# A change to a kernel

A Trainium2 kernel in raw Bass. Each change is traced through the code before it is run; then its result is given, and at the end why.

## The inputs

From the reference program:

~~~python
kernel_name = 'mk_flamingo_gated_d2_seqx_r4_2cfd16'
~~~

The reference program's inputs, by name, type and shape:

~~~text
x: float32 [4, 512, 512]
ctx_1024: float32 [4, 512, 256]
g_xattn: float32 [2]
g_ffn: float32 [2]
L0_xattn_Wq: float32 [128, 256]
L0_xattn_bq: float32 [128]
L0_xattn_Wk: float32 [128, 256]
L0_xattn_bk: float32 [128]
L0_ffn_Wg: float32 [8, 512, 512]
L0_ffn_Wu: float32 [8, 512, 512]
L0_ffn_Wd: float32 [8, 512, 512]
L0_ffn_Ga: float32 [2, 512, 64]
L0_ffn_Gb: float32 [2, 64, 512]
L0_ffn_Ua: float32 [2, 512, 64]
L0_ffn_Ub: float32 [2, 64, 512]
L0_ffn_Da: float32 [2, 512, 64]
L0_ffn_Db: float32 [2, 64, 512]
L0_ffn_Wr: float32 [512, 8]
L0_ffn_temperature: float32 [1]
L1_xattn_Wq: float32 [512, 512]
L1_xattn_bq: float32 [512]
L1_xattn_Wk: float32 [256, 512]
L1_xattn_bk: float32 [512]
L1_xattn_Wv: float32 [256, 512]
L1_xattn_bv: float32 [512]
L1_xattn_Wkv_dca: float32 [256, 1024]
L1_xattn_bkv_dca: float32 [1024]
L1_xattn_qn_w: float32 [32]
L1_xattn_qn_b: float32 [32]
L1_xattn_kn_w: float32 [32]
L1_xattn_kn_b: float32 [32]
L1_xattn_kn_dca_w: float32 [32]
L1_xattn_kn_dca_b: float32 [32]
L1_xattn_Wo: float32 [512, 512]
L1_xattn_bo: float32 [512]
L1_ffn_rms_weight: float32 [512]
L1_ffn_router_w: float32 [512, 8]
L1_ffn_w_gate: float32 [8, 512, 256]
L1_ffn_w_up: float32 [8, 512, 256]
L1_ffn_w_down: float32 [8, 256, 512]
L1_ffn_sw_gate: float32 [512, 256]
L1_ffn_sw_up: float32 [512, 256]
L1_ffn_sw_down: float32 [256, 512]
~~~

## The kernel

This version passes the check below. Parts that the changes do not touch are left out, as marked.

~~~python
import concourse.bass as bass
from concourse import mybir
from contextlib import ExitStack
LOWER = 0.5 - 0.28768207245178085
CENTER = 0.36787944117144233
class Queue:
    def __init__(self, name):
        self.name, self.items, self.count = name, [], 0
    def op(self, fn, *waits, inc=True):
        self.items.append((fn, waits, (self.name, 1) if inc else None))
        self.count += inc
        return (self.name, self.count)
    def replay(self, eng, sems):
        seen = {}
        for fn, waits, inc in self.items:
            for name, value in waits:
                if value > seen.get(name, 0):
                    eng.wait_ge(sems[name], value)
                    seen[name] = value
            ins = fn(eng) if fn else None
            if inc:
                ins.then_inc(sems[inc[0]], inc[1])
class Turns:
    def __init__(self, places):
        self.places, self.at, self.free, self.held = places, 0, [()] * len(places), [False] * len(places)
    def take(self):
        i = next(j % len(self.places) for j in range(self.at, self.at + len(self.places))
                 if not self.held[j % len(self.places)])
        self.at = i + 1
        self.held[i] = True
        return i, self.places[i], self.free[i]
    def release(self, i, *tokens):
        self.free[i], self.held[i] = tokens, False
def flamingo(nc, a, out):
    f32, f32r = mybir.dt.float32, mybir.dt.float32r
    ALU, ACT, X_ = mybir.AluOpType, mybir.ActivationFunctionType, mybir.AxisListType.X
    P = 128
    SCALE = 32.0 ** -0.5
    pe, act, dve, pool, sp = (Queue(n) for n in ("pe", "act", "dve", "pool", "sp"))
    streams = {}
    def dma(dst, src, stream, *waits):
        sp.items.append((lambda e: e.dma_start(dst, src), waits, (stream, 16)))
        streams[stream] = streams.get(stream, 0) + 16
        return (stream, streams[stream])
    keep = ExitStack()
    def tensors(stack):
        return lambda name, shape, dt=f32: stack.enter_context(nc.sbuf_tensor(name, shape, dt))
    sb = tensors(keep)
    PS = keep.enter_context(nc.psum_tensor("PS", [P, 8, 512], f32))
    X = sb("X", [P, 16, 512])
    ident = sb("ident", [P, P])
    TG = sb("TG", [P, 4])
    graw = sb("graw", [P, 4])
    tinv = sb("tinv", [P, 2])
    RANK = sb("RANK", [P, 8])
    mhalf = sb("mhalf", [P, 64])
    WT = sb("WT", [P, 16, 8])
    st = sb("st", [P, 16, 6])
    mv = sb("mv", [P, 16, 2])
    vv = sb("vv", [P, 64])
    yy = sb("yy", [P, 64])
    tt_ = sb("tt_", [P, 64])
    rw, rs = [], []
    def barrier():
        for q in (pe, act, dve, pool, sp):
            q.items.append((None, tuple((o.name, o.count) for o in (pe, act, dve, pool) if o is not q), None))
    dma(graw[:, :], a["g"], "ld_c")
    cl = dma(tinv[:, 0:1], a["temp"], "ld_c")
    t = pool.op(lambda e: e.memset(ident[:, :], 0.0))
    t_id = pool.op(lambda e: e.affine_select(out=ident[:, :], in_=ident[:, :], compare_op=ALU.not_equal, fill=1.0,
                                             base=0, pattern=[[-1, P]], channel_multiplier=1), t)
    t_mh = pool.op(lambda e: e.memset(mhalf[:, :], -0.5))
    for i in range(8):
        t_rank = dve.op(lambda e, i=i: e.memset(RANK[:, i:i + 1], 8.0 - i))
    t_tg = act.op(lambda e: e.activation(TG[:, :], graw[:, :], ACT.Tanh), cl)
    t_ti = dve.op(lambda e: e.reciprocal(tinv[:, 1:2], tinv[:, 0:1]), cl)
    dve.items.append((None, (t_tg,), None))
    factors = Turns(list(range(4)))
    def rsqrt(var, eps, n, *waits, q=pool):
        i, _, free = factors.take()
        v, y, w = (x[:, 16 * i:16 * i + n] for x in (vv, yy, tt_))
        t = q.op(lambda e: e.tensor_scalar(v, var, eps, None, ALU.add), *waits)
        t = q.op(lambda e: e.tensor_tensor(y, v, mhalf[:, 0:n], ALU.pow), t, *free)
        t = q.op(lambda e: e.tensor_tensor(w, y, y, ALU.mult), t)
        t = q.op(lambda e: e.tensor_tensor(w, w, v, ALU.mult), t)
        t = q.op(lambda e: e.tensor_scalar(w, w, -0.5, 1.5, ALU.mult, ALU.add), t)
        return i, y, q.op(lambda e: e.tensor_tensor(y, y, w, ALU.mult), t)
    def rsqrt_of(src, scale, eps, n, q, t):
        i, _, free = factors.take()
        v, y, w = (x[:, 16 * i:16 * i + n] for x in (vv, yy, tt_))
        t = dve.op(lambda e: e.tensor_scalar(v, src, scale, eps, ALU.mult, ALU.add), t, *free)
        t = pool.op(lambda e: e.tensor_tensor(y, v, mhalf[:, 0:n], ALU.pow), t)
        if q is dve:
            for _ in range(2):
                yield
        t = q.op(lambda e: e.tensor_tensor(w, y, y, ALU.mult), t)
        t = q.op(lambda e: e.tensor_tensor(w, w, v, ALU.mult), t)
        t = q.op(lambda e: e.tensor_scalar(w, w, -0.5, 1.5, ALU.mult, ALU.add), t)
        return i, y, q.op(lambda e: e.tensor_tensor(y, y, w, ALU.mult), t)
    def row_stats(ts, *waits):
        for i in ts:
            s = dve.op(lambda e, i=i: e.bn_stats(st[:, i, :], X[:, i, :]), *waits)
        for i in ts:
            s = dve.op(lambda e, i=i: e.bn_aggr(mv[:, i, :], st[:, i, :]), s)
        return s
    def transpose4(src, banks, *waits):
        i, bank, free = banks.take()
        def fn(e):
            for c in range(4):
                last = e.transpose(PS[:, bank, c * P:(c + 1) * P], src(c), ident[:, :])
            return last
        return i, bank, pe.op(fn, *waits, *free)
    def mm3(e, out_, a_, b_, start, stop):
        e.matmul(out_, a_[0], b_[0], start=start, stop=False)
        e.matmul(out_, a_[0], b_[1], start=False, stop=False)
        return e.matmul(out_, a_[1], b_[0], start=False, stop=stop)
    def both(pair, *index):
        return tuple(x[index] for x in pair)
    def pair_of(sb, name, shape):
        return tuple(sb(name + h, shape, f32r) for h in "hl")
    ALL = slice(None)
    def split(dst, src, q, *waits):
        th = act.op(lambda e: e.activation(dst[0], src, ACT.Copy), *waits)
        return th, q.op(lambda e: e.tensor_tensor(dst[1], src, dst[0].bitcast(f32), ALU.subtract), th)
    def row_tools(sb, tag, NW, wide):
        WK_ = [sb(f"wrk{tag}{i}", [P, 512]) for i in range(NW)]
        gsum = [sb(f"gsum{tag}{i}", [P, 4, 16]) for i in range(4)]
        rows, stats = Turns(WK_), Turns(gsum)
        def head_norm(src, t, dst, *free, wide=wide):
            s3 = src[:, :].rearrange("p (h d) -> p h d", d=32)
            gi, gs, gfree = stats.take()
            def b32(v):
                return v.unsqueeze(2).to_broadcast([P, 16, 32])
            t = dve.op(lambda e: e.tensor_reduce(gs[:, 0, :], s3, axis=X_, op=ALU.add), t, *gfree)
            t = dve.op(lambda e: e.tensor_scalar(gs[:, 1, :], gs[:, 0, :], 1.0 / 32, None, ALU.mult), t)
            t = wide.op(lambda e: e.tensor_tensor(s3, s3, b32(gs[:, 1, :]), ALU.subtract), t)
            yield
            if wide is pool:
                yield
            i, sq, fr = rows.take()
# ... lines 141 to 144 left out
            rows.release(i, t)
            iq, y, t = yield from rsqrt_of(gs[:, 2, :], 1.0 / 32, 1e-6, 16, wide, t)
            if wide is pool:
                yield
            t = wide.op(lambda e: e.tensor_tensor(dst.rearrange("p (h d) -> p h d", d=32), s3, b32(y), ALU.mult),
                       t, *free)
            stats.release(gi, t)
            factors.release(iq, t)
            return t
        return rows, head_norm
    def rounds(*gens):
        gens = list(gens)
        while gens:
            gens = [g for g in gens if next(g, "done") != "done"]
    Kd = nc.dram_tensor("Kd", (4, 4, 2, P, 512), f32, kind="Internal").ap()
    Vd = nc.dram_tensor("Vd", (4, 512, 512), f32, kind="Internal").ap()
# ... lines 161 to 163 left out
    sb = tensors(ph)
    wqT, wkT = pair_of(sb, "wqT", [P, 2, P]), pair_of(sb, "wkT", [P, 2, P])
    bqk = sb("bqk", [P, 2])
    CT = [sb("CTa", [P, 2, 512])] * 2
    qT = [pair_of(sb, "qTa", [P, 512])] * 2
    kT = [pair_of(sb, "kTa", [P, 512])] * 2
    CY = [pair_of(sb, f"CY{i}", [P, 2, 768]) for i in range(2)]
    AT = [sb(f"ATa{i}", [P, 4, 512]) for i in range(2)]
    ATT = pair_of(sb, "ATTa", [P, 4, 512])
    XN = [sb(f"XNa{i}", [P, 512]) for i in range(2)]
    XT = pair_of(sb, "XTa", [P, 4, 512])
# ... lines 175 to 179 left out
    def load_ct(b):
        for c in range(2):
            ct_loaded[b] = dma(CT[0][:, c, :], a["ctxT"][b, c * P:(c + 1) * P, :], "ld_ct", *used_ct[0])
    def split_ct(b):
        s_ = b % 2
        for lo, to, n in ((0, 0, 512), (384, 512, 112), (496, 752, 16)):
            th, tl = split(both(CY[s_], ALL, ALL, slice(to, to + n)), CT[0][:, :, lo:lo + n], dve, ct_loaded[b],
                           *cy_used[s_], *cy_free[s_], *t_zero)
        used_ct[0] = (tl,)
        cy_ready[b] = (th, tl)
        if b < 3:
            load_ct(b + 1)
# ... lines 192 to 210 left out
    for c in CY:
        for x in c:
            t_zero.append(pool.op(lambda e, x=x: e.memset(x[:, :, 624:752].bitcast(f32), 0.0)))
    split_ct(0)
    w_free = []
# ... lines 216 to 219 left out
    def stats():
        for g in range(4):
            for i in range(4 * g, 4 * g + 4):
                t = row_stats([i], xl[i | 3])
                if i % 2:
                    yield
            sl = slice(4 * g, 4 * g + 4)
            i, y, r = rsqrt(mv[:, sl, 1], 1e-5, 4, t, t_mh)
            r = pool.op(lambda e, y=y, sl=sl: e.tensor_scalar(rstd0[:, sl], y, 1.0, None, ALU.mult), r)
            factors.release(i, r)
            r = pool.op(lambda e, sl=sl: e.tensor_tensor(nmr[:, sl], mv[:, sl, 0], rstd0[:, sl], ALU.mult), r)
            first[g] = pool.op(lambda e, sl=sl: e.tensor_scalar(nmr[:, sl], nmr[:, sl], -1.0, None, ALU.mult), r)
            yield
    def l0_front(b):
        s_, made = b % 2, []
        for j, (w, dst) in enumerate(((wqT, qT[s_]), (wkT, kT[s_]))):
            i, bank, free = banks.take()
            def fn(e, w=w, bank=bank):
                for c in range(2):
                    last = mm3(e, PS[:, bank, :], both(w, ALL, c), both(CY[s_], ALL, c, slice(0, 512)), c == 0, c == 1)
                return last
            made.append((i, bank, pe.op(fn, *w_split, *cy_ready[b], *free)))
# ... lines 242 to 253 left out
        for m in range(6):
# ... lines 255 to 260 left out
            if 1 <= m < 5:
# ... lines 262 to 264 left out
                t = dve.op(lambda e, k=k, bank=bank: e.tensor_reduce(
                    mx[:, 0, k:k + 1], PS[:, bank, :], axis=X_, op=ALU.max), t)
                t = dve.op(lambda e, k=k: e.tensor_scalar(mx[:, 1, k:k + 1], mx[:, 0, k:k + 1], -1.0, None, ALU.mult), t)
                done[n] = act.op(lambda e, k=k, n=n, bank=bank: e.activation(
                    AT[s_][:, n, :], PS[:, bank, :], ACT.Exp, bias=mx[:, 1, k:k + 1],
                    accum_out=sm[:, 0, k:k + 1]), t, *used_at[s_])
                banks.release(i, done[n])
            if m < 4:
                i, bank, free = banks.take()
                got[m] = i, bank, pe.op(lambda e, n=m, bank=bank: mm3(
                    e, PS[:, bank, :], both(qT[s_], ALL, slice(n * P, (n + 1) * P)), both(kT[s_], ALL), True, True),
                    th, tl, *free)
                used_qk[0] = (got[m][2],)
            yield
        l0_tok[b] = at
    def l0_back(b):
        s_ = b % 2
        tats, txt = [], []
        def normal(n):
            k = b * 4 + n
            return act.op(lambda e, k=k, n=n: e.activation(
                XN[n % 2][:, :], X[:, k, :], ACT.Identity, bias=nmr[:, k:k + 1], scale=rstd0[:, k:k + 1]),
                first[b], *xn_free[n % 2])
        def row(n, xn):
            i, bank, t = transpose4(lambda c: XN[n % 2][:, c * P:(c + 1) * P], banks, xn, t_id)
            xn_free[n % 2] = (t,)
            def drain():
                txt.extend(split(both(XT, ALL, ALL, slice(n * P, (n + 1) * P)),
                                 PS[:, bank, :].rearrange("p (c t) -> p c t", c=4), dve, t, *att_free[0]))
                banks.release(i, *txt[-2:])
            return drain
        def weights(c):
            i, bank, t = transpose4(lambda n: AT[s_][:, n, c * P:(c + 1) * P], banks, l0_tok[b])
            used_at[s_] = (t,)
            def drain():
                tats.extend(split(both(ATT, ALL, c), PS[:, bank, :], dve, t, *att_free[0]))
                banks.release(i, *tats[-2:])
            return drain
# ... lines 303 to 311 left out
            drain()
        while b not in l0_tok:
            yield
        for c in range(4):
            drain = weights(c)
            yield
            drain()
        yield
        for n in range(4):
            k = b * 4 + n
            i, bank, free = banks.take()
            for h in range(2):
                def fn(e, h=h, n=n, bank=bank):
                    for c in (2 * h, 2 * h + 1):
                        last = mm3(e, PS[:, bank, :], both(XT, ALL, c, slice(n * P, (n + 1) * P)),
                                   both(ATT, ALL, c), c == 0, c == 3)
                    return last
                t = pe.op(fn, *txt, *tats, *free)
                if n == 3 and h:
                    att_free[0] = (t,)
                yield
            x_ = dve.op(lambda e, k=k, bank=bank: e.scalar_tensor_tensor(
                X[:, k, :], PS[:, bank, :], TG[:, 0:1], X[:, k, :], ALU.mult, ALU.add), t, t_tg)
            banks.release(i, x_)
    KN = [sb("KN", [P, 4, 512])] * 2
    VO = [sb(f"VO{i}", [P, 512]) for i in range(2)]
    KH = [sb(f"KH{i}", [P, 512], f32r) for i in range(2)]
    KL = [sb(f"KL{i}", [P, 512], f32r) for i in range(2)]
    rows, head_norm = row_tools(sb, "a", 7, dve)
    Kb = Turns([6, 7])
    kn_free, vo_free, kh_free = [()], [(), ()], [(), ()]
    def keys_values(b):
        s_ = b % 2
        def key_tile(n):
            i, bank, free = Kb.take()
            t = project_tile(n, WK, WKd, bank, free)
            wi, wk, fr = rows.take()
            bias = bk3 if n == 3 else bk
            yield
            t = dve.op(lambda e: e.tensor_tensor(wk[:, :], PS[:, bank, :], bias[:, :], ALU.add), t, wl1, *fr)
            Kb.release(i, t)
            kn_t[n] = yield from head_norm(wk, t, KN[s_][:, n, :], *kn_free[0])
            rows.release(wi, kn_t[n])
        def value_tile(n):
            i, bank, free = Kb.take()
            t = project_tile(n, WV, WVd, bank, free)
            vo, bias = VO[n % 2], bv3 if n == 3 else bv
            yield
            t = dve.op(lambda e: e.tensor_tensor(vo[:, :], PS[:, bank, :], bias[:, :], ALU.add), t, wl1, *vo_free[n % 2])
            Kb.release(i, t)
            vo_free[n % 2] = (dma(Vd[b, n * P:(n + 1) * P, :], vo[:, :], f"st_v{n % 2}", t),)
            yield
        def project_tile(n, w, wd, bank, free):
            prods = [(w, n * P if n < 3 else 512, c) for c in range(2)]
            if n == 3:
                prods += [(wd, 640, c) for c in range(2)]
            def fn(e):
                for j, (w_, o, c) in enumerate(prods):
                    last = mm3(e, PS[:, bank, :], both(CY[s_], ALL, c, slice(o, o + P)), both(w_, ALL, c),
                               j == 0, j == len(prods) - 1)
                return last
            t = pe.op(fn, *w_free, *cy_ready[b], *free)
            cy_free[s_] = (t,)
            return t
        def key_group(g):
# ... lines 377 to 387 left out
            yield
            tl = pool.op(lambda e: e.tensor_tensor(
                kl[:, :], wk[:, :], kh[:, :].bitcast(f32), ALU.subtract), th, *kh_free[g % 2])
            rows.release(wi, tl)
            dma(Kd[b, g, 0], kh[:, :].bitcast(f32), f"st_k{g % 2}", th)
            kh_free[g % 2] = (dma(Kd[b, g, 1], kl[:, :].bitcast(f32), f"st_k{g % 2}", tl),)
            yield
        kn_t = [None] * 4
        for tile in (key_tile, value_tile):
            for n in range(4):
                active.append(tile(n))
                yield
        kv_done.append(b)
        while None in kn_t:
            yield
        for g in range(4):
# ... lines 404 to 406 left out
    def l0_all():
        for b in range(4):
            gens = [l0_back(b)] + ([l0_front(0)] if b == 0 else [])
            if b < 3:
                while b - 1 not in kv_done and b >= 1:
                    gens[:] = [g for g in gens if next(g, "done") != "done"]
                    yield
# ... lines 414 to 421 left out
    def kv_all():
        for b in range(4):
            while b not in cy_ready:
                yield
            for _ in keys_values(b):
                active[:] = [x for x in active if next(x, "done") != "done"]
                yield
        while active:
            active[:] = [x for x in active if next(x, "done") != "done"]
            yield
# ... lines 432 to 435 left out
    def router_top2(sc, mask, k, m_, *waits):
        sh = [P, 16, 8]
        def bc(v):
            return v[:, :].unsqueeze(2).to_broadcast(sh)
        rk = RANK[:, :].unsqueeze(1).to_broadcast(sh)
        t = waits
        for r in range(2):
            t = dve.op(lambda e: e.tensor_reduce(m_[:, :], sc[:, :, :], axis=X_, op=ALU.max), *t)
            t = dve.op(lambda e: e.tensor_tensor(k[:, :, :], sc[:, :, :], bc(m_), ALU.is_equal), t)
            t = dve.op(lambda e: e.tensor_tensor(k[:, :, :], k[:, :, :], rk, ALU.mult), t, t_rank)
            t = dve.op(lambda e: e.tensor_reduce(m_[:, :], k[:, :, :], axis=X_, op=ALU.max), t)
            t = dve.op(lambda e: e.tensor_tensor(k[:, :, :], k[:, :, :], bc(m_), ALU.is_equal), t)
            if r == 0:
                t = dve.op(lambda e: e.tensor_copy(mask[:, :, :], k[:, :, :]), t)
                t = (dve.op(lambda e: e.scalar_tensor_tensor(
                    sc[:, :, :], k[:, :, :], -10.0, sc[:, :, :], ALU.mult, ALU.add), t),)
            else:
                t = dve.op(lambda e: e.tensor_tensor(mask[:, :, :], mask[:, :, :], k[:, :, :], ALU.add), t)
        return t
    def moe(L, F, experts, n_router, weigh, scaled, lora):
        ph = ExitStack()
        sb = tensors(ph)
        NF = F // P
        rw[:] = [sb(f"rw{L}{i}", [P, 16, 8]) for i in range(6)]
        rs[:] = [sb(f"rs{L}{i}", [P, 16]) for i in range(4)]
        SCL, OFF = (sb(f"{n}{L}", [P, 16]) for n in ("SCL", "OFF"))
        HH = sb(f"HH{L}", [P, 4, 2048], f32r)
        HL = sb(f"HL{L}", [P, 4, 2048], f32r)
        W = {"g": [sb(f"Wg{L}{h}", [P, 4, F], f32r) for h in "hl"],
             "u": [sb(f"Wu{L}{h}", [P, 4, F], f32r) for h in "hl"],
             "d": [sb(f"Wd{L}{h}", [P, NF, 512], f32r) for h in "hl"]}
        STG = [sb(f"STG{L}{i}", [P, 4 * F]) for i in range(2)]
        SG = sb(f"SG{L}", [P, NF, 512])
        MT = [sb(f"MT{L}{i}", [P, 512]) for i in range(2)]
        MH = sb(f"MH{L}", [P, NF, 512], f32r)
        ML = sb(f"ML{L}", [P, NF, 512], f32r)
        RB = sb(f"RB{L}", [P, 4, 16], f32r)
        LG = sb(f"LG{L}", [P, 16, 8])
        RR = sb(f"RR{L}", [P, 4, 8])
        if scaled:
            rmsw = sb(f"rmsw{L}", [P, 4])
            rl = dma(rmsw[:, :], a["rmsw"], f"ld_r{L}")
        if lora:
            LA = sb(f"LA{L}", [64, 512])
            LB = sb(f"LB{L}", [64, 512])
        banks = Turns(list(range(8)))
        rl = dma(RR[:, :, :], a[f"router{L}"].rearrange("(c p) e -> p c e", p=P), f"ld_r{L}")
        slot_free = {"g": (), "u": (), "d": ()}
        ready = {}
        stage_free = [(), ()]
        lora_free = [()]
        nst = [0]
        def prep(e_, which):
            if e_ >= len(experts):
                return
            s_ = nst[0] % 2
            nst[0] += 1
            stg = STG[s_]
            src = experts[e_][which]
            cols = F if which in "gu" else 512
            t = dma(stg[:, :].rearrange("p (c f) -> p c f", f=cols), src.rearrange("(c p) f -> p c f", p=P),
                    f"ld_s{L}{s_}", *stage_free[s_])
            if lora and e_ < 2:
                dma(LA[:, :], a[f"lora_{which}a"][e_], f"ld_l{L}", *lora_free[0])
                tl = dma(LB[:, :], a[f"lora_{which}b"][e_], f"ld_l{L}", *lora_free[0])
                for c in range(4):
                    i, bank, free = banks.take()
                    tm = pe.op(lambda e, c=c, bank=bank: e.matmul(
                        PS[:, bank, :], LA[:, c * P:(c + 1) * P], LB[:, :], start=True, stop=True), tl, *free)
                    td = dve.op(lambda e, c=c, bank=bank, stg=stg: e.tensor_tensor(
                        stg[:, c * 512:(c + 1) * 512], PS[:, bank, :], stg[:, c * 512:(c + 1) * 512], ALU.add), tm, t)
                    banks.release(i, td)
                lora_free[0] = (tm,)
                t = td
            wh, wl_ = (w[:, :, :].rearrange("p c f -> p (c f)") for w in W[which])
            th = act.op(lambda e: e.activation(wh, stg[:, :], ACT.Copy), t, *slot_free[which])
            tl = dve.op(lambda e: e.tensor_tensor(wl_, stg[:, :], wh.bitcast(f32), ALU.subtract), th, *slot_free[which])
            stage_free[s_] = (tl,)
            ready[e_, which] = (th, tl)
        factor_ready = {}
        def factor_group(g):
            sl = slice(4 * g, 4 * g + 4)
            s = row_stats(range(4 * g, 4 * g + 4))
            iq, y, r = rsqrt(mv[:, sl, 1], 1e-5, 4, s)
            if scaled:
                r = pool.op(lambda e: e.tensor_tensor(OFF[:, sl], y, y, ALU.mult), r)
                r = pool.op(lambda e: e.tensor_tensor(OFF[:, sl], OFF[:, sl], mv[:, sl, 1], ALU.mult), r)
                iq2, y2, r = rsqrt(OFF[:, sl], 1e-6, 4, r)
                r = pool.op(lambda e: e.tensor_tensor(SCL[:, sl], y, y2, ALU.mult), r)
                factors.release(iq2, r)
            else:
                r = pool.op(lambda e: e.tensor_scalar(SCL[:, sl], y, 1.0, None, ALU.mult), r)
            factors.release(iq, r)
            r = pool.op(lambda e: e.tensor_tensor(OFF[:, sl], mv[:, sl, 0], SCL[:, sl], ALU.mult), r)
            factor_ready[g] = pool.op(lambda e: e.tensor_scalar(OFF[:, sl], OFF[:, sl], -1.0, None, ALU.mult), r)
        def to_parts(k, i, bank, t):
            if scaled:
                for c in range(4):
                    th = act.op(lambda e, c=c: e.activation(
                        HH[:, c, k * P:(k + 1) * P], PS[:, bank, c * P:(c + 1) * P], ACT.Copy,
                        scale=rmsw[:, c:c + 1]), t, rl)
                for c in range(4):
                    tl = dve.op(lambda e, c=c: e.scalar_tensor_tensor(
                        HL[:, c, k * P:(k + 1) * P], PS[:, bank, c * P:(c + 1) * P], rmsw[:, c:c + 1],
                        HH[:, c, k * P:(k + 1) * P].bitcast(f32), ALU.mult, ALU.subtract), th)
            else:
                th, tl = split(both((HH, HL), ALL, ALL, slice(k * P, (k + 1) * P)),
                               PS[:, bank, :].rearrange("p (c t) -> p c t", c=4), dve, t)
            banks.release(i, th, tl)
            hr[k // 4] = (th, tl)
        sg_free, mt_free = [()] * NF, [(), ()]
        m_free = [()] * NF
        nmt = [0]
        sg_t, m_t = {}, {}
        def gate(e_, j):
            wh, wl_ = W["g"]
            for f in range(NF):
                i, bank, free = banks.take()
                def fn(e, f=f, bank=bank):
                    for c in range(4):
                        rh_, rl_ = (h[:, c, j * 512:(j + 1) * 512] for h in (HH, HL))
                        fs = slice(f * P, (f + 1) * P)
                        e.matmul(PS[:, bank, :], wh[:, c, fs], rh_, start=c == 0, stop=False)
                        e.matmul(PS[:, bank, :], wh[:, c, fs], rl_, start=False, stop=False)
                        last = e.matmul(PS[:, bank, :], wl_[:, c, fs], rh_, start=False, stop=c == 3)
                    return last
                t = t_pe = pe.op(fn, *ready[e_, "g"], *hr[j], *free)
                yield
                t = act.op(lambda e, f=f, bank=bank: e.activation(SG[:, f, :], PS[:, bank, :], ACT.Silu),
                           t, *sg_free[f])
                sg_t[f] = t
                banks.release(i, t)
                if f == NF - 1:
                    slot_free["g"] = (t_pe,)
        def up(e_, j):
            wh, wl_ = W["u"]
            for f in range(NF):
                i, bank, free = banks.take()
                def fn(e, f=f, bank=bank):
                    for c in range(4):
                        rh_, rl_ = (h[:, c, j * 512:(j + 1) * 512] for h in (HH, HL))
                        fs = slice(f * P, (f + 1) * P)
                        e.matmul(PS[:, bank, :], wh[:, c, fs], rh_, start=c == 0, stop=False)
                        e.matmul(PS[:, bank, :], wh[:, c, fs], rl_, start=False, stop=False)
                        last = e.matmul(PS[:, bank, :], wl_[:, c, fs], rh_, start=False, stop=c == 3)
                    return last
                t = t_pe = pe.op(fn, *ready[e_, "u"], *free)
                yield
                n = nmt[0] % 2
                nmt[0] += 1
                tm = dve.op(lambda e, f=f, n=n, bank=bank: e.tensor_tensor(
                    MT[n][:, :], PS[:, bank, :], SG[:, f, :], ALU.mult), t, sg_t[f], *mt_free[n])
                banks.release(i, tm)
                sg_free[f] = (tm,)
                th = act.op(lambda e, f=f, n=n: e.activation(MH[:, f, :], MT[n][:, :], ACT.Copy), tm, *m_free[f])
                tl = pool.op(lambda e, f=f, n=n: e.tensor_tensor(
                    ML[:, f, :], MT[n][:, :], MH[:, f, :].bitcast(f32), ALU.subtract), th, *m_free[f])
                mt_free[n] = (tl,)
                m_t[f] = (th, tl)
                if f == NF - 1:
                    slot_free["u"] = (t_pe,)
        def down(e_, j, final):
            wh, wl_ = W["d"]
            for q in range(4):
                i, bank, free = banks.take()
                def fn(e, q=q, bank=bank):
                    for f in range(NF):
                        mh, ml = (m[:, f, q * P:(q + 1) * P] for m in (MH, ML))
                        e.matmul(PS[:, bank, :], mh, wh[:, f, :], start=f == 0, stop=False)
                        e.matmul(PS[:, bank, :], mh, wl_[:, f, :], start=False, stop=False)
                        last = e.matmul(PS[:, bank, :], ml, wh[:, f, :], start=False, stop=f == NF - 1)
                    return last
                waits = [w for f in range(NF) for w in m_t[f]]
                t = pe.op(fn, *ready[e_, "d"], *waits, *free)
                k = 4 * j + q
                w = WT[:, k, e_:e_ + 1] if e_ < n_router else TG[:, 3:4]
                tx = dve.op(lambda e, k=k, w=w, bank=bank: e.scalar_tensor_tensor(
                    X[:, k, :], PS[:, bank, :], w, X[:, k, :], ALU.mult, ALU.add), t, twt)
                banks.release(i, tx)
                if final:
                    dma(out[k * P:(k + 1) * P, :], X[:, k, :], "st_out", tx)
            for f in range(NF):
                m_free[f] = (t,)
            slot_free["d"] = (t,)
        hr = {}
        turned = None
        gens = [gate(0, 0), up(0, 0)]
        factor_group(0)
        for k in range(17):
            if k in (2, 6, 10):
                factor_group((k + 2) // 4)
            last = turned
            if k < 16:
                n = nmt[0] % 2
                nmt[0] += 1
                xn = act.op(lambda e, k=k, n=n: e.activation(
                    MT[n][:, :], X[:, k, :], ACT.Identity, bias=OFF[:, k:k + 1], scale=SCL[:, k:k + 1]),
                    factor_ready[k // 4], *mt_free[n])
                i, bank, t = transpose4(lambda c, n=n: MT[n][:, c * P:(c + 1) * P], banks, xn)
                mt_free[n] = (t,)
                turned = k, i, bank, t
            if last:
                to_parts(*last)
            if k == 1:
                rh = act.op(lambda e: e.activation(RB[:, :, 0:8], RR[:, :, :], ACT.Copy), rl)
                rlo = dve.op(lambda e: e.tensor_tensor(
                    RB[:, :, 8:16], RR[:, :, :], RB[:, :, 0:8].bitcast(f32), ALU.subtract), rh)
            if k in (1, 3):
                prep(0, "gu"[k // 2])
            if k > 4:
                while gens and next(gens[0], "done") == "done":
                    gens.pop(0)
        while gens:
            if next(gens[0], "done") == "done":
                gens.pop(0)
        prep(0, "d")
        i, rbank, rfree = banks.take()
        for j in range(4):
            i2, bank, free = banks.take()
            js = slice(j * 512, (j + 1) * 512)
            def fn(e, bank=bank, js=js):
                for c in range(4):
                    e.matmul(PS[0:16, bank, :], RB[:, c, :], HH[:, c, js], start=c == 0, stop=False)
                    last = e.matmul(PS[0:8, bank, :], RB[:, c, 0:8], HL[:, c, js], start=False, stop=c == 3)
                return last
            t = pe.op(fn, *hr[j], rh, rlo, *free)
            n = nmt[0] % 2
            nmt[0] += 1
            t = act.op(lambda e, n=n, bank=bank: e.activation(MT[n][0:16, :], PS[0:16, bank, :], ACT.Copy),
                       t, *mt_free[n])
            banks.release(i2, t)
            def fn(e, j=j, n=n):
                for c in range(4):
                    o = (4 * j + c) * 16
                    last = e.transpose(PS[:, rbank, o:o + 16], MT[n][0:16, c * P:(c + 1) * P], ident[0:16, 0:16])
                return last
            t = pe.op(fn, t, *rfree)
            mt_free[n] = (t,)
        lg = PS[:, rbank, 0:256].rearrange("p (k e) -> p k e", e=16)
        t2 = dve.op(lambda e: e.tensor_copy(LG[:, :, :], lg[:, :, 8:16]), t)
        t2 = dve.op(lambda e: e.tensor_tensor(LG[:, :, :], lg[:, :, 0:8], LG[:, :, :], ALU.add), t2)
        banks.release(i, t2)
        twt, _ = weigh(LG[:, :, :], t2)
        def all_of(gen):
            for _ in gen:
                pass
        steps = [(e_, j) for e_ in range(len(experts)) for j in range(4)]
        for n, (e_, j) in enumerate(steps):
            nxt = steps[n + 1] if n + 1 < len(steps) else None
            if nxt:
                all_of(gate(*nxt))
                if nxt[1] == 3:
                    prep(nxt[0] + 1, "g")
            down(e_, j, L == 1 and e_ == len(experts) - 1)
            if j == 3:
                prep(e_ + 1, "d")
            if nxt:
                all_of(up(*nxt))
                if nxt[1] == 3:
                    prep(nxt[0] + 1, "u")
        barrier()
        ph.close()
    def bc8(v):
        return v[:, :].unsqueeze(2).to_broadcast([P, 16, 8])
    def weigh0(lg, t):
        z, s_, w, fb, k, mask = rw
        a_, b_, c_, d_ = rs
        t = tf = dve.op(lambda e: e.tensor_scalar(z[:, :, :], lg, tinv[:, 1:2], None, ALU.mult), t, t_ti)
        t = act.op(lambda e: e.activation(s_[:, :, :], z[:, :, :], ACT.Tanh, scale=0.5), t)
        t = dve.op(lambda e: e.tensor_scalar(s_[:, :, :], s_[:, :, :], 1.0, 0.5, ALU.add, ALU.mult), t)
        t1 = dve.op(lambda e: e.tensor_scalar(z[:, :, :], s_[:, :, :], LOWER, None, ALU.is_ge), t)
        t2 = dve.op(lambda e: e.tensor_scalar(mask[:, :, :], s_[:, :, :], 0.5, None, ALU.is_le), t)
        t3 = dve.op(lambda e: e.tensor_scalar(k[:, :, :], s_[:, :, :], CENTER, None, ALU.subtract), t)
        t3 = dve.op(lambda e: e.scalar_tensor_tensor(
            k[:, :, :], k[:, :, :], -1.0, k[:, :, :], ALU.mult, ALU.max), t3)
# ... lines 711 to 714 left out
        t = dve.op(lambda e: e.tensor_reduce(a_[:, :], w[:, :, :], axis=X_, op=ALU.add), t)
        tn = dve.op(lambda e: e.tensor_scalar(b_[:, :], a_[:, :], 1e-8, None, ALU.is_lt), t)
        t = dve.op(lambda e: e.tensor_copy(s_[:, :, :], fb[:, :, :]), tb)
        t = router_top2(fb, mask, k, c_, t)
        t = dve.op(lambda e: e.tensor_tensor(s_[:, :, :], s_[:, :, :], mask[:, :, :], ALU.mult), t)
        t = dve.op(lambda e: e.tensor_reduce(c_[:, :], s_[:, :, :], axis=X_, op=ALU.add), t)
        t = dve.op(lambda e: e.tensor_scalar(c_[:, :], c_[:, :], 1e-8, None, ALU.max), t)
        t = dve.op(lambda e: e.reciprocal(c_[:, :], c_[:, :]), t)
        t = dve.op(lambda e: e.tensor_tensor(c_[:, :], c_[:, :], b_[:, :], ALU.mult), t, tn)
# ... lines 724 to 727 left out
        t = dve.op(lambda e: e.tensor_reduce(c_[:, :], w[:, :, :], axis=X_, op=ALU.add), t)
        t = dve.op(lambda e: e.tensor_scalar(c_[:, :], c_[:, :], 1e-8, None, ALU.max), t)
        t = dve.op(lambda e: e.reciprocal(c_[:, :], c_[:, :]), t)
        t = dve.op(lambda e: e.tensor_scalar(c_[:, :], c_[:, :], TG[:, 2:3], None, ALU.mult), t)
        return dve.op(lambda e: e.tensor_tensor(WT[:, :, :], w[:, :, :], bc8(c_), ALU.mult), t), tf
    def weigh1(lg, t):
# ... lines 734 to 746 left out
        t = dve.op(lambda e: e.reciprocal(c_[:, :], c_[:, :]), t)
        t = dve.op(lambda e: e.tensor_scalar(c_[:, :], c_[:, :], TG[:, 3:4], None, ALU.mult), t)
        return dve.op(lambda e: e.tensor_tensor(WT[:, :, :], w[:, :, :], bc8(c_), ALU.mult), t), tf
    moe(0, 512, [{"g": a["Wg0"][e_], "u": a["Wu0"][e_], "d": a["Wd0"][e_]} for e_ in range(8)],
        8, weigh0, False, True)
    ph = ExitStack()
    sb = tensors(ph)
    NPB = 3
    Wq, Wo = pair_of(sb, "Wq1", [P, 4, 512]), pair_of(sb, "Wo1", [P, 4, 512])
    bq, bt = (sb(f"{n}1", [P, 512]) for n in ("bq", "bt"))
    XS = pair_of(sb, "XS1", [P, 4, 512])
    QN = [sb(f"QN1{i}", [P, 4, 512]) for i in range(2)]
    V = [sb(f"V1{i}", [P, 4, 512]) for i in range(2)]
    TH = [sb("TH", [P, 512], f32r)]
    TL = [sb("TL", [P, 512], f32r)]
    QS = [sb(f"QS{i}", [96, 4, 512], f32r) for i in range(2)]
    KS = [sb(f"KS{i}", [96, 4, 512], f32r) for i in range(2)]
    Pt = [sb(f"Pt{i}", [P, 2, 512]) for i in range(NPB)]
    PT = [sb(f"PT{i}", [P, 2, 512]) for i in range(2)]
    CX = pair_of(sb, "CX1", [P, 4, 512])
    mxs = sb("mxs", [P, 4, 2, 4])
    ssum = sb("ssum", [P, 4, 6])
    RS = [sb(f"RS1{i}", [P, 4, 2, 4]) for i in range(2)]
    rows, head_norm = row_tools(sb, "b", 7, pool)
    w2_raw = ((V[1], Wq, "Wq1"), (QN[1], Wo, "Wo1"))
    w2_loaded = [dma(raw[:, :, :], a[name].rearrange("(c p) f -> p c f", p=P), "ld_w2" + name)
# ... lines 773 to 775 left out
    def split_w2(j):
        w2[j] = split(both(w2_raw[j][1], ALL, ALL, ALL), w2_raw[j][0][:, :, :], dve, w2_loaded[j])
# ... lines 778 to 787 left out
    def xrows(b):
        for k in range(4 * b, 4 * b + 4):
            s = row_stats([k])
            yield
        iq, y, r = rsqrt(mv[:, 4 * b:4 * b + 4, 1], 1e-5, 4, s)
        yield
        yield
# ... lines 795 to 797 left out
        for n in range(5):
            if n < 4:
                if n:
                    wi, wk, fr = rows.take()
                xn = dve.op(lambda e, n=n, wk=wk: e.tensor_scalar(
                    wk[:, :], X[:, 4 * b + n, :], mv[:, 4 * b + n, 0:1], y[:, n:n + 1], ALU.subtract, ALU.mult), r, *fr)
                now = wi, wk, xn
            if n:
                i, bank, t = transpose4(lambda c, wk=last[1]: wk[:, c * P:(c + 1) * P], Mb, last[2])
                rows.release(last[0], t)
                def drain(n=n - 1, i=i, bank=bank, t=t):
                    ts = split(both(XS, ALL, ALL, slice(n * P, (n + 1) * P)),
                               PS[:, bank, :].rearrange("p (c t) -> p c t", c=4), dve, t, *free_of["xt"])
                    xs_t.extend(ts)
                    Mb.release(i, *ts)
                drains.append(drain)
            last = now
            yield "stop"
        factors.release(iq, xn)
        tok["xs", b], tok["read", b] = xs_t, xn
    def queries(b):
        tok["v", b] = dma(V[b % 2][:, :, :], Vd[b].rearrange("(n p) f -> p n f", p=P), f"ld_v{b % 2}",
                          *kv_stored, *v_free[b % 2])
        for n in range(4):
            i, bank, free = Mb.take()
            for c in range(4):
                t = pe.op(lambda e, n=n, c=c, bank=bank: mm3(
                    e, PS[:, bank, :], both(XS, ALL, c, slice(n * P, (n + 1) * P)), both(Wq, ALL, c), c == 0, c == 3),
                    *tok["xs", b], *w2[0], *free)
                if c < 3:
                    yield
            free_of["xt"] = (t,)
            def drain(n=n, i=i, bank=bank, t=t):
                wi, wk, fr = rows.take()
                td = dve.op(lambda e: e.tensor_tensor(wk[:, :], PS[:, bank, :], bq[:, :], ALU.add), t, wl2, *fr)
                Mb.release(i, td)
                norms.append(norm_tile(b, n, wi, wk, td))
            drains.append(drain)
            yield "stop"
    def norm_tile(b, n, wi, wk, td):
        td = yield from head_norm(wk, td, QN[b % 2][:, n, :], *free_of[f"qn{b % 2}"],
                                  wide=pool if b else dve)
        rows.release(wi, td)
        tok["qn", b] = td
        if n == 3:
            tok["full", b] = True
    def stacks(b, g):
        s_ = g % 2
        for p, part in enumerate((0, 0, 1)):
            tk = dma(KS[s_][32 * p:32 * p + 32, :, :].bitcast(f32),
                     Kd[b, g, part].rearrange("(h r) t -> r h t", r=32), f"ks{s_}", *kv_stored, *stack_free[s_])
        i, bank, t = transpose4(lambda n: QN[b % 2][:, n, g * P:(g + 1) * P], Tb, tok["qn", b])
        if g == 3:
            free_of[f"qn{b % 2}"] = (t,)
        wi, wk, fr = rows.take()
        ty = act.op(lambda e: e.activation(
            wk[:, :], PS[:, bank, :], ACT.Identity, bias=lnp[:, 1:2], scale=lnp[:, 0:1]), t, t_lnp, *fr)
        Tb.release(i, ty)
        TH_, TL_ = TH[0], TL[0]
        yield
        th = act.op(lambda e: e.activation(TH_[:, :], wk[:, :], ACT.Copy), ty, *free_of["th"])
        yield
        tl = pool.op(lambda e: e.tensor_tensor(
            TL_[:, :], wk[:, :], TH_[:, :].bitcast(f32), ALU.subtract), th, *free_of["th"])
        rows.release(wi, tl)
        for p, part, t in ((0, TH_, th), (2, TH_, th), (1, TL_, tl)):
            for hl in range(4):
                td = dma(QS[s_][32 * p:32 * p + 32, hl, :].bitcast(f32), part[32 * hl:32 * hl + 32, :].bitcast(f32),
                         f"qs{s_}", t, *stack_free[s_])
        free_of["th"] = (td,)
        tok["stack", b, g] = (tk, td)
        yield
    fast, slow, tails, factor_rows = [], [], [], []
    units = [(b, g, q, pr) for b in range(4) for g in range(4) for q in range(4) for pr in range(2)]
    def scores(n):
# ... lines 873 to 875 left out
        def fn(e):
            for j in range(2):
                last = e.matmul(PS[:, bk_[j], :], QS[s_][:, 2 * pr + j, q * P:(q + 1) * P],
                                KS[s_][:, 2 * pr + j, :], start=True, stop=True)
            return last
# ... lines 881 to 886 left out
        t1 = dve.op(lambda e: e.tensor_reduce(mxs[:, m, 0, 2:4], PS[:, b0:b0 + 2, 496:512], axis=X_, op=ALU.max), t)
        t1 = dve.op(lambda e: e.tensor_scalar(mxs[:, m, 1, :], mxs[:, m, 0, :], -SCALE, None, ALU.mult), t1)
        tok["max", n] = (t1, i, b0, old)
    def exponentials(n):
        m, pb = n % 4, Pt[n % NPB]
        t1, i, b0, old = tok["max", n]
        for j in range(2):
            act.op(lambda e, j=j: e.activation(
                pb[:, j, 0:496], PS[:, b0 + j, 0:496], ACT.Exp, bias=mxs[:, m, 1, j:j + 1], scale=SCALE,
                accum_out=ssum[:, m, j:j + 1]), t1, *p_free[n % NPB], *old)
            te = act.op(lambda e, j=j: e.activation(
                pb[:, j, 496:512], PS[:, b0 + j, 496:512], ACT.Exp, bias=mxs[:, m, 1, 2 + j:3 + j], scale=SCALE,
                accum_out=ssum[:, m, 2 + j:3 + j]), t1)
        Sb.release(i, te)
        tok["exp", n] = te
# ... lines 902 to 928 left out
    def turn(n):
        pb, pt = Pt[n % NPB], PT[n % 2]
        for j in range(2):
            i, bank, t = transpose4(lambda c, j=j: pb[:, j, c * P:(c + 1) * P], Tb, *tok["p", n])
            if j == 0:
                t_ = act.op(lambda e, j=j, bank=bank: e.activation(pt[:, j, :], PS[:, bank, :], ACT.Copy),
                            t, *pt_free[n % 2])
            else:
                t_ = dve.op(lambda e, j=j, bank=bank: e.tensor_copy(pt[:, j, :], PS[:, bank, :]),
                            t, *pt_free[n % 2])
# ... lines 939 to 947 left out
        def fn(e):
            for c in range(4):
                for j in range(2):
                    h = 2 * pr + j
                    last = e.matmul(PS[32 * h:32 * h + 32, bank, q * P:(q + 1) * P],
                                    V[b % 2][:, c, (4 * g + h) * 32:(4 * g + h) * 32 + 32],
                                    pt[:, j, c * P:(c + 1) * P], start=c == 0, stop=c == 3,
                                    tile_position=(0, 32 * h))
            return last
# ... lines 957 to 965 left out
    def mixed(b, g, wi, wk, t):
        while b and ("projected", b - 1) not in tok:
            yield
        ts = split(both(CX, ALL, g), wk[:, :], pool, t, *free_of["cx"])
        rows.release(wi, *ts)
        tok["cxt", b] = ts
    def project(b, ring=Mb):
        for n in range(4):
            tb = pool.op(lambda e, k=4 * b + n: e.tensor_tensor(X[:, k, :], X[:, k, :], bt[:, :], ALU.add),
                         tok["read", b], t_bt)
            i, bank, free = ring.take()
            for c in range(4):
                t = pe.op(lambda e, n=n, c=c, bank=bank: mm3(
                    e, PS[:, bank, :], both(CX, ALL, c, slice(n * P, (n + 1) * P)), both(Wo, ALL, c), c == 0, c == 3),
                    *tok["cxt", b], *w2[1], *free)
                if c < 3:
                    yield
            if n == 3:
                free_of["cx"] = (t,)
            def drain(n=n, k=4 * b + n, i=i, bank=bank, t=t, tb=tb):
                if n == 3:
                    tok["projected", b] = True
                t_ = dve.op(lambda e: e.scalar_tensor_tensor(
                    X[:, k, :], PS[:, bank, :], TG[:, 1:2], X[:, k, :], ALU.mult, ALU.add), t, tb)
                ring.release(i, t_)
            drains.append(drain)
            yield "stop"
    def drain_all():
        while drains:
            drains.pop(0)()
    def run(gen):
        for y in gen:
            drain_all()
            if y == "stop":
                norms[:] = [x for x in norms if next(x, "done") != "done"]
# ... lines 1001 to 1008 left out
    free_of["qn1"] = w2[1]
    t_bt = dve.op(lambda e: e.tensor_scalar(bt[:, :], bt[:, :], TG[:, 1:2], None, ALU.mult), wl2)
    rounds(stacks(0, 0))
    slow.append(xrows(1))
    def advance(gens, times=1):
        for _ in range(times):
            while gens:
                y = next(gens[0], "done")
                if y == "stop":
                    return
                if y != "done":
                    break
                gens.pop(0)
    def finish(gens):
        while gens:
            drain_all()
            advance(gens)
        drain_all()
    scores(0)
    for n in range(len(units) + 3):
        m = n % 32
        if n < len(units):
            b, g, q, pr = units[n]
            exponentials(n)
        if 1 <= n <= len(units):
            small(n - 1)
        if n + 1 < len(units):
            scores(n + 1)
        drain_all()
        if 2 <= n <= len(units) + 1:
            turn(n - 2)
        if n >= 3:
            mix(n - 3)
        if n < len(units):
            if m % 8 == 0 and g < 3:
                fast.append(stacks(b, g + 1))
            if m == 4 and b:
                slow.append(project(b - 1))
            if m == (4 if b else 0) and b < 3:
                slow.append(queries(b + 1))
                if b < 2:
                    slow.append(xrows(b + 2))
            if m == 25 and b < 3:
                while ("full", b + 1) not in tok:
                    drain_all()
                    advance(slow)
                    norms[:] = [x for x in norms if next(x, "done") != "done"]
                fast.append(stacks(b + 1, 0))
            advance(factor_rows)
            norms[:] = [x for x in norms if next(x, "done") != "done"]
            advance(fast)
            advance(slow, 2 if m >= 4 or not b else 1)
            advance(tails)
        else:
            advance(factor_rows)
    slow.append(project(3, Tb))
    finish(fast)
    finish(tails)
    finish(slow)
    barrier()
    ph.close()
    experts = [{"g": a["Wg1"][e_], "u": a["Wu1"][e_], "d": a["Wd1"][e_]} for e_ in range(8)]
    experts.append({"g": a["sg"], "u": a["su"], "d": a["sd"]})
    moe(1, 256, experts, 8, weigh1, True, False)
    sems = {n: keep.enter_context(nc.semaphore("s_" + n)) for n in ("pe", "act", "dve", "pool", *streams)}
    with keep:
        block = keep.enter_context(nc.Block())
        @block.sync
        def _(eng):
            sp.replay(eng, sems)
            eng.wait_ge(sems["st_out"], streams["st_out"])
        @block.tensor
        def _(eng):
            pe.replay(eng, sems)
        @block.scalar
        def _(eng):
            act.replay(eng, sems)
        @block.vector
        def _(eng):
            dve.replay(eng, sems)
        @block.gpsimd
        def _(eng):
            pool.replay(eng, sems)
def kernel(**inputs):
    import numpy as np
# ... lines 1094 to 1096 left out
    def rows(x, n=128):
        return np.broadcast_to(x.reshape(1, -1), (n, x.size))
    def per_head(x):
        return np.stack([x[..., 0:32], x[..., 32:64]])
# ... lines 1101 to 1130 left out
    arrays = {"in_" + n: np.ascontiguousarray(x) for n, x in arrays.items()}
    nc = bacc.Bacc("TRN2", target_bir_lowering=False, num_devices=1)
    aps = {n[3:]: nc.dram_tensor(n, x.shape, mybir.dt.from_np(x.dtype), kind="ExternalInput").ap()
           for n, x in arrays.items()}
    out = nc.dram_tensor("out_0", (2048, 512), mybir.dt.float32, kind="ExternalOutput").ap()
# ... lines 1136 to 1139 left out
~~~

## The check

Each version is built for the chip and then run in the instruction-level simulator with its race detector on. The run must end, and the outputs must be finite and agree with the reference within bounds. A version can fail by a data race, a semaphore race, a deadlock, NaN or inf, wrong values, a read of memory that it has not written, or a refusal by the build. The simulator fills memory that was never written with NaN and refuses most reads of bytes that still belong to an earlier tile. The race detector takes semaphore waits and drains, with what follows from them, as order. Queue order serves between TensorE's matmuls and transposes, except in the row-tile case below; on another engine it does not order a compute instruction's write after an earlier compute instruction's read, whatever the distance. It also counts as data races, when nothing orders them, two engines on one PSUM bank and 32-partition quadrant, reads included; two matmuls from different row tiles of one tiling mode into one bank and quadrant; and two Pool instructions in which different Q7 cores both read or both write the same 16 partitions, the cores being counted from each operand's start partition. A wait on an engine's compute instruction covers its earlier compute instructions. Most reads of SBUF or PSUM bytes last written under another tensor's name are refused, padding included.

## Change 1, to the kernel above

~~~diff
--- before.py
+++ after.py
@@ -103,6 +103,25 @@
         for i in ts:
             s = dve.op(lambda e, i=i: e.bn_aggr(mv[:, i, :], st[:, i, :]), s)
         return s
+    SCL, OFF = (sb(n, [P, 16]) for n in ("SCL", "OFF"))
+    factor_ready = {}
+    def factor_group(g, scaled):
+        sl = slice(4 * g, 4 * g + 4)
+        if g in factor_ready:
+            return
+        s = row_stats(range(4 * g, 4 * g + 4))
+        iq, y, r = rsqrt(mv[:, sl, 1], 1e-5, 4, s)
+        if scaled:
+            r = pool.op(lambda e: e.tensor_tensor(OFF[:, sl], y, y, ALU.mult), r)
+            r = pool.op(lambda e: e.tensor_tensor(OFF[:, sl], OFF[:, sl], mv[:, sl, 1], ALU.mult), r)
+            iq2, y2, r = rsqrt(OFF[:, sl], 1e-6, 4, r)
+            r = pool.op(lambda e: e.tensor_tensor(SCL[:, sl], y, y2, ALU.mult), r)
+            factors.release(iq2, r)
+        else:
+            r = pool.op(lambda e: e.tensor_scalar(SCL[:, sl], y, 1.0, None, ALU.mult), r)
+        factors.release(iq, r)
+        r = pool.op(lambda e: e.tensor_tensor(OFF[:, sl], mv[:, sl, 0], SCL[:, sl], ALU.mult), r)
+        factor_ready[g] = pool.op(lambda e: e.tensor_scalar(OFF[:, sl], OFF[:, sl], -1.0, None, ALU.mult), r)
     def transpose4(src, banks, *waits):
         i, bank, free = banks.take()
         def fn(e):
@@ -333,6 +352,9 @@
             x_ = dve.op(lambda e, k=k, bank=bank: e.scalar_tensor_tensor(
                 X[:, k, :], PS[:, bank, :], TG[:, 0:1], X[:, k, :], ALU.mult, ALU.add), t, t_tg)
             banks.release(i, x_)
+        yield
+        if b < 3:
+            factor_group(b, False)
     KN = [sb("KN", [P, 4, 512])] * 2
     VO = [sb(f"VO{i}", [P, 512]) for i in range(2)]
     KH = [sb(f"KH{i}", [P, 512], f32r) for i in range(2)]
@@ -458,7 +480,6 @@
         NF = F // P
         rw[:] = [sb(f"rw{L}{i}", [P, 16, 8]) for i in range(6)]
         rs[:] = [sb(f"rs{L}{i}", [P, 16]) for i in range(4)]
-        SCL, OFF = (sb(f"{n}{L}", [P, 16]) for n in ("SCL", "OFF"))
         HH = sb(f"HH{L}", [P, 4, 2048], f32r)
         HL = sb(f"HL{L}", [P, 4, 2048], f32r)
         W = {"g": [sb(f"Wg{L}{h}", [P, 4, F], f32r) for h in "hl"],
@@ -512,22 +533,6 @@
             tl = dve.op(lambda e: e.tensor_tensor(wl_, stg[:, :], wh.bitcast(f32), ALU.subtract), th, *slot_free[which])
             stage_free[s_] = (tl,)
             ready[e_, which] = (th, tl)
-        factor_ready = {}
-        def factor_group(g):
-            sl = slice(4 * g, 4 * g + 4)
-            s = row_stats(range(4 * g, 4 * g + 4))
-            iq, y, r = rsqrt(mv[:, sl, 1], 1e-5, 4, s)
-            if scaled:
-                r = pool.op(lambda e: e.tensor_tensor(OFF[:, sl], y, y, ALU.mult), r)
-                r = pool.op(lambda e: e.tensor_tensor(OFF[:, sl], OFF[:, sl], mv[:, sl, 1], ALU.mult), r)
-                iq2, y2, r = rsqrt(OFF[:, sl], 1e-6, 4, r)
-                r = pool.op(lambda e: e.tensor_tensor(SCL[:, sl], y, y2, ALU.mult), r)
-                factors.release(iq2, r)
-            else:
-                r = pool.op(lambda e: e.tensor_scalar(SCL[:, sl], y, 1.0, None, ALU.mult), r)
-            factors.release(iq, r)
-            r = pool.op(lambda e: e.tensor_tensor(OFF[:, sl], mv[:, sl, 0], SCL[:, sl], ALU.mult), r)
-            factor_ready[g] = pool.op(lambda e: e.tensor_scalar(OFF[:, sl], OFF[:, sl], -1.0, None, ALU.mult), r)
         def to_parts(k, i, bank, t):
             if scaled:
                 for c in range(4):
@@ -620,10 +625,10 @@
         hr = {}
         turned = None
         gens = [gate(0, 0), up(0, 0)]
-        factor_group(0)
+        factor_group(0, scaled)
         for k in range(17):
             if k in (2, 6, 10):
-                factor_group((k + 2) // 4)
+                factor_group((k + 2) // 4, scaled)
             last = turned
             if k < 16:
                 n = nmt[0] % 2
@@ -679,6 +684,7 @@
         def all_of(gen):
             for _ in gen:
                 pass
+        factor_ready.clear()
         steps = [(e_, j) for e_ in range(len(experts)) for j in range(4)]
         for n, (e_, j) in enumerate(steps):
             nxt = steps[n + 1] if n + 1 < len(steps) else None
@@ -1044,6 +1050,8 @@
                 fast.append(stacks(b, g + 1))
             if m == 4 and b:
                 slow.append(project(b - 1))
+            if m == 18 and b:
+                factor_group(b - 1, True)
             if m == (4 if b else 0) and b < 3:
                 slow.append(queries(b + 1))
                 if b < 2:
~~~

### Trace

1. The diff, hunk by hunk.
   - Hunk 1 puts `SCL, OFF` ([P,16], 64 B each), `factor_ready` and `factor_group(g, scaled)` at the outer level, with an early return when `g in factor_ready`.
   - Hunk 2 adds a `yield` at the end of `l0_back`, then `factor_group(b, False)` for b = 0..2. It touches X, st, mv, vv/yy/tt_, SCL and OFF.
   - Hunks 3 and 4 remove the tensors and the function from `moe`.
   - Hunk 5 passes `scaled` at the calls in `moe`.
   - Hunk 6 clears `factor_ready` after routing.
   - Hunk 7 calls `factor_group(b - 1, True)` at m == 18 for b = 1..3. No DMA, bank or semaphore is added.

2. Names and space. `sb` is rebound later, but at the definition it is `tensors(keep)`, so SCL and OFF live for the whole kernel. The attention phase grows by 128 B.
   - The visible keep tensors are 32768+512+16+16+8+32+256+512+384+128+768 = 35400 B.
   - The attention tensors are Wq/Wo 32768, bq/bt 4096, XS 16384, QN 16384, V 16384, TH/TL 4096, QS 16384, KS 16384, Pt 12288, PT 8192, CX 16384, small ones 480, rows 14336 and gsum 1024, which is 175584 B.
   - Together that is 210984, and 211112 with the change. The usable space is about 208 KiB (about 212,800), so about 1,700 B remain.
   - `lnp` is allocated in left-out lines, and the printed lines use two of its columns. Another 2048 B tensor would already have broken the earlier version. The sum fits unless unseen small tensors fill almost exactly this gap.

3. Which values do the skipped groups carry? In the first layer, `factor_group(b, False)` follows all four `x_` writes of batch b. X[4b..4b+3] is not written again before `moe(0)`. `moe(0)` calls groups 0, 1, 2, 3, of which 0..2 return at once and group 3 is computed at k = 10. Every `factor_ready[k // 4]` exists, since k = 12 comes after k = 10. `factor_ready.clear()` comes after the k loop, and the tokens were consumed while tracing. Attention then fills 0..2 with scaled values, and `moe(1)` computes only 3. The right flag reaches each layer.

4. Is X final at m == 18? `project(b - 1)` is appended at m == 4. Each tile has three plain yields and one "stop".
   - `advance(slow, 2)` takes c = 0, 1 in one iteration, then c = 2 and the stop in the next, so a tile takes two iterations.
   - Starting at m = 4, four tiles end at m = 11, and the last drain runs in `drain_all()` at m = 12. That leaves six iterations of slack.
   - What can stand before project in `slow`? For b = 1 it is `xrows(2)`. By the m == 25 loop of b = 0, queries(1) is finished. `xrows(2)` has six plain yields and five stops in the printed lines, so about eight iterations. Iterations 25..31 and 0..3 give eleven, though one step each in the last four. Lines 795 to 797 are left out.
   - For b = 2, xrows(3) has the same budget. For b = 3 nothing stands before it but queries(3), already forced.
   - The final X is queued before the stats, with margin.

5. Does `bn_stats` in attention read X after a wait? `row_stats` gets no waits, and the X write is a VectorE `scalar_tensor_tensor`. The Trainium skill (VectorE, DRAIN) says a same-engine read after a write needs a semaphore. Between m = 12 and m = 18 VectorE runs `scores`, where `tensor_scalar(mxs...)` waits on `t1`, a later VectorE token. Such a wait covers the X write. Closed.

6. The same question in the first layer is tighter. The last `x_` of n = 3 is followed only by `yield`, then four `bn_stats`, the fourth of which reads X[4b+3].
   - The yield lets one round of other generators run. A key tile emits the bias add and then `tensor_reduce(gs...)`, which waits on that add. `l0_front` emits a `tensor_scalar` that waits on its `tensor_reduce`. Either puts a VectorE self-wait past `x_`.
   - A value tile alone emits one add and no self-wait. `key_group` and the rest of `l0_all` are partly left out, so the round's content cannot be fixed for b = 0, 1, 2. The next front or next keys are likely to be running. This remains the open risk.

7. WAR on mv and st in the first layer. `bn_aggr` overwrites mv[:, sl], which Pool read for `rstd0` and `nmr`. VectorE's `x_` waits on the PE, which waits on `txt`, behind the transpose of XN, behind `first[b]`, the last Pool op of that group. The read is finished. The earlier `bn_aggr` read of st is behind the same chain. In attention the Pool read of variance is behind `r`, which `xn` on VectorE waited for, and VectorE's own reads of mv by `xn` lie before many self-waits.

8. vv, yy and tt_ slots. `rsqrt` writes `v` waiting only on `s`. With a previous VectorE user (`wide` is dve), `factors.release(iq, t)` was traced earlier, so `s` is a later count of the same engine and covers it. With a Pool user, the `-0.5, 1.5` step waited on the product reading v, so Pool's own wait passed it. y takes `*free`. Later takers wait for the released `r`. `rsqrt(OFF...)` starts after `r`.

9. Can `factors.take` run out of its four places? At m = 18 the scaled call needs two.
   - `norm_tile` on Pool holds one place over a single printed yield, and a new norm starts every two iterations, so about one is held. `xrows` follows queries in `slow`, and queries(b+1) occupies about m = 12..19, so it holds none.
   - In the first layer, key tiles hold a place across two yields, about two held, and one more is asked. Four places suffice in the printed lines.

10. OFF and SCL between layers. ScalarE reads them in `moe(0)`; the Pool writes in attention come after `barrier()`, where Pool waits for ScalarE's count. Inside the scaled branch each Pool op waits on `r` before reusing OFF. All operands are SBUF fp32 on Pool, and `bn_stats` stays on VectorE. GpSimd touches no PSUM.

11. The waits that left with the removed blocks. `barrier` does not wait for an engine's own count, and formerly `bn_aggr` gave VectorE a self-wait at the start of `moe`. Now VectorE's first write into phase memory in `moe(1)` is HL or RB. It waits on `th` or `rh` from ScalarE, which passed a barrier wait on VectorE's count. Pool's ML writes wait on ScalarE likewise. For `moe(0)` the barrier would be in left-out lines 432 to 435.
   - ScalarE's read of X waits on `factor_ready`, and Pool's token follows VectorE's stats, which follow the X writes. This closes through those tokens.

12. Deadlock. Every wait names a token already traced, so no cycle forms. The additional yield delays `l0_all` by one round per batch only.

13. Weighing. Values, flags, slots and phase reuse close. The riskiest access is `bn_stats` of X[4b+3] right after `x_` in the first layer. The added `yield` probably brings in a self-wait such as `head_norm`'s `tensor_reduce` on the bias add. If it does not, a data race is met first. Space and factor places are lesser risks. The forecast is a pass, with that reservation.

Verdict before the run: it passes the check (chance of passing: 71 in 100).

### Result

The version failed with a data race.

~~~text
RaceCondition: Single-core race (core 0)
READ(X) without proper synchronization with prior op WRITE(X) which is DVE instruction #189, but this READ is only synchronized with DVE instructions through #186.
Prior Instruction I-16675 : DVE TensorScalarPtr wait:S[s_pe]>=48 out=[dt.float32@X_set+1536:[[8192, 128], [1, 512]]] in=[dt.float32@PS_set+2560:[[4096, 128], [1, 512]], dt.float32@TG_set:[[4, 128], [1, 1]], dt.float32@X_set+1536:[[8192, 128], [1, 512]]] op0=AluOpType.mult reverse0=False op1=AluOpType.add reverse1=False apply_transpose=False is_tensor_scalar_addr=False is_scalar_tensor_tensor=True is_tensor_tensor_scan=False negate_second_output=False  update:S[s_dve]++1
Current Instruction I-16679 : DVE BNStats out=[dt.float32@st_set+18:[[96, 128], [1, 6]]] in=[dt.float32@X_set+1536:[[8192, 128], [1, 512]]]  update:S[s_dve]++1
~~~

## Trying a fix

Step 6 found this. WRITE #189 is the `x_` of n = 3 in `l0_back`; the READ is the fourth `bn_stats` of `factor_group(0, False)`: `X_set+1536` is X[:, 3, :] and `st_set+18` is st[:, 3, :]. VectorE's order reaches only #186, so `x_` must be passed as a wait.

~~~diff
--- before.py
+++ after.py
@@ -106,9 +106,9 @@
     SCL, OFF = (sb(n, [P, 16]) for n in ("SCL", "OFF"))
     factor_ready = {}
-    def factor_group(g, scaled):
+    def factor_group(g, scaled, *waits):
         sl = slice(4 * g, 4 * g + 4)
         if g in factor_ready:
             return
-        s = row_stats(range(4 * g, 4 * g + 4))
+        s = row_stats(range(4 * g, 4 * g + 4), *waits)
         iq, y, r = rsqrt(mv[:, sl, 1], 1e-5, 4, s)
         if scaled:
@@ -355,5 +355,5 @@
         yield
         if b < 3:
-            factor_group(b, False)
+            factor_group(b, False, x_)
     KN = [sb("KN", [P, 4, 512])] * 2
     VO = [sb(f"VO{i}", [P, 512]) for i in range(2)]
~~~

`x_` is the newest X write of the batch, so one VectorE wait covers all four tiles for b = 0, 1, 2, whatever the other generators emit. Its token is already traced, so no cycle arises, and space and factor places are unchanged. The attention call stands behind later waits on VectorE tokens, and group 3 behind those of `prep`. A second race hidden by the first, at m == 18 or resting on left-out lines, is the remaining risk. Chance of passing: 86 in 100.

The patched version passed the check.

The run confirms that a wait on `x_` closes the reported race; the patched version was not run on a chip. It cures the fault and keeps every part of the change. All four `bn_stats` of a batch now stand behind the last `x_`, though only the fourth reads that tile. One sentence of the try needs a correction: in `moe(1)`, where `lora` is false, the `prep` calls before group 3 wait on no VectorE token. There group 3 is ordered by ScalarE's wait on VectorE's count in `barrier()`, which VectorE's wait on ScalarE's `th` in `prep` carries on. The printed code shows no other place to mend: the attention call needed no token in this check.

## Why change 1 failed

The rule comes from the check and the message: on VectorE a read after a write needs a semaphore wait or a drain, and queue order does not serve. Before the change the group's statistics were traced only in `moe(0)`. For the early batches, many VectorE waits on VectorE tokens, such as those in `head_norm`, were traced between `x_` and the read.

On the chip, the Trainium skill (VectorE, DRAIN) says a same-engine read after write is unsafe without a semaphore, but that one intervening DVE op removed the stale read in its measurements. The three `bn_stats` of tiles 0 to 2 intervene here, so likely only the checker objects; not run.

The trace in hindsight. Step 6 reached the right pair and left it as "the open risk". A key tile or `l0_front` can bring a VectorE self-wait, but the step was wrong that either one does so whenever it runs: the first step of `key_tile` traces only the projection on the PE, and `rsqrt_of` on VectorE has a `yield` with nothing traced before the next one. The message shows that no self-wait covering `x_` came in that round. A `yield` carries no token: it orders tracing only. The step itself noted that a value tile adds no self-wait. The printed code showed `row_stats(...)` called without waits and `x_` waiting only on `t, t_tg`, so no line of the pair closed it. Step 13 then called a self-wait probable and gave 71 for a pass with its own riskiest access unclosed.

Step 11 holds for ScalarE's read of X: `factor_ready` rests on Pool's wait for the last `bn_aggr`, and a wait on an engine's compute instruction covers its earlier compute instructions, `x_` included. Step 5 holds as well: the patched version passes with the attention call left without a token. The space sum in step 2 recounts correctly, with about 1,700 B left over the printed tensors.

To carry over. When a statistics pass is moved right behind the VectorE write it reads, look for a wait or a drain that covers the write and stands on the read or before it in the queue; a generator `yield` or neighbouring work that may or may not be traced there is not an order.
